# A change to a kernel

A Trainium2 kernel in raw Bass. Each change is traced through the code before it is run; then its result is given, and at the end why.

## The inputs

From the reference program:

~~~python
kernel_name = 'mk_decoder_preln_d2_seqx_r8_3070c4'
~~~

The reference program's inputs, by name, type and shape:

~~~text
x: float32 [4, 256, 256]
ctx_1024: float32 [4, 256, 128]
fside_BxSx2_0: float32 [4, 256, 2]
L0_attn_w_qkv: float32 [768, 256]
L0_attn_b_qkv: float32 [768]
L0_attn_w_out: float32 [256, 256]
L0_attn_b_out: float32 [256]
L0_xattn_Wq: float32 [128, 128]
L0_xattn_bq: float32 [128]
L0_xattn_Wk: float32 [128, 128]
L0_xattn_bk: float32 [128]
L0_ffn_weight1: bfloat16 [704, 256]
L0_ffn_weight2: bfloat16 [704, 256]
L0_ffn_weight3: bfloat16 [256, 704]
L1_attn_W_in: float32 [3080, 256]
L1_attn_conv_w: float32 [2560, 4]
L1_attn_conv_b: float32 [2560]
L1_attn_A: float32 [8]
L1_attn_D: float32 [8]
L1_attn_dt_bias: float32 [8]
L1_attn_norm_weight: float32 [512]
L1_attn_W_out: float32 [256, 512]
L1_xattn_Wq: float32 [256, 256]
L1_xattn_Wkv: float32 [128, 512]
L1_xattn_Wout: float32 [256, 256]
L1_xattn_bout: float32 [256]
L1_ffn_ln1_w: float32 [256]
L1_ffn_ln2_w: float32 [256]
L1_ffn_Wq: float32 [256, 4096]
L1_ffn_Wk: float32 [256, 512]
L1_ffn_Wv: float32 [256, 512]
L1_ffn_Wo: float32 [4096, 256]
L1_ffn_Wr: float32 [256, 32]
L1_ffn_expert_bias: float32 [32]
L1_ffn_Wg: float32 [32, 256, 128]
L1_ffn_Wu: float32 [32, 256, 128]
L1_ffn_Wd: float32 [32, 128, 256]
L1_ffn_Wsg: float32 [256, 128]
L1_ffn_Wsu: float32 [256, 128]
L1_ffn_Wsd: float32 [128, 256]
~~~

## The kernel

This version passes the check below. Parts that the changes do not touch are left out, as marked.

~~~python
from contextlib import ExitStack
import concourse.bass as bass
from concourse import mybir
F32 = mybir.dt.float32
BF16 = mybir.dt.bfloat16
F32R = mybir.dt.float32r
ALU = mybir.AluOpType
ACT = mybir.ActivationFunctionType
AX = mybir.AxisListType
P = 128
B = 4
S = 256
D = 256
T = B * S
NT = T // P
KD = D // P
BANK = 512
# ... lines 18 to 29 left out
        self.ident = self.sb("ident", [P, P])
        self.ones_row = self.sb("ones_row", [1, P])
        self.minus_half = self.sb("minus_half", [P, 64])
        self.ps = ctx.enter_context(nc.psum_tensor("ps", [P, 8, BANK], F32))
    def sb(self, name, shape, dt=F32, ctx=None):
        return (ctx or self.ctx).enter_context(self.nc.sbuf_tensor(name, shape, dt))
    def sem(self, name):
        self.sems.append(self.nc.alloc_semaphore(name=name))
        return self.sems[-1]
# ... lines 39 to 43 left out
    def __init__(self, core, name, ctx, src, banks, rms=False, out=None, outT=None, weight=None):
        self.core, self.src, self.banks, self.rms, self.weight = core, src, banks, rms, weight
# ... lines 46 to 57 left out
        self.s_turned = core.sem(name + "_pair_turned")
        self.s_T = core.sem(name + "_T_ready")
    def vector(self, e, src_ready=None):
        for t in range(NT):
            if src_ready is not None:
                src_ready(e, t)
            e.bn_stats(self.stats[:, t, :], self.src[:, t, :]).then_inc(self.s_stats, 1)
        for t in range(NT):
            e.wait_ge(self.s_stats, t + 1)
            e.bn_aggr(self.mv[:, t, :], self.stats[:, t, :]).then_inc(self.s_mv, 1)
        e.wait_ge(self.s_rstd, 1)
        for t in range(NT):
            if self.rms:
                e.tensor_scalar(self.out[:, t, :], self.src[:, t, :], self.rstd[:, t:t + 1], None,
                                ALU.mult).then_inc(self.s_n, 1)
            else:
                e.tensor_scalar(self.out[:, t, :], self.src[:, t, :], self.mv[:, t, 0:1],
                                self.rstd[:, t:t + 1], ALU.subtract, ALU.mult).then_inc(self.s_n, 1)
# ... lines 76 to 87 left out
    def tensor(self, e):
        for pair in range(NT // 2):
            e.wait_ge(self.s_n, 2 * pair + 2)
            if pair >= 2:
                e.wait_ge(self.s_T, pair - 1)
            bank = self.core.ps[:, self.banks[pair % 2], :].rearrange("p (k t) -> p k t", k=KD)
            for j in range(2):
                for k in range(KD):
                    mm = e.transpose(bank[:, k, j * P:(j + 1) * P],
                                     self.out[:, 2 * pair + j, k * P:(k + 1) * P], self.core.ident[:])
            mm.then_inc(self.s_turned, 1)
# ... lines 99 to 111 left out
def small_head_attention(core, tag, nh, w, io, rope):
    nc, ps = core.nc, core.ps
# ... lines 114 to 118 left out
    HV = 32
# ... lines 120 to 126 left out
    scale = float(hd) ** -0.5
    S_BANK, T_BANK, AV_BANK, G_BANK, RING_BANK = 0, 2, 4, 5, 6
# ... lines 129 to 149 left out
    with ExitStack() as ctx:
        sb = lambda n, s, dt=F32: core.sb(tag + n, s, dt, ctx)
        sem = lambda n: core.sem(tag + n)
# ... lines 153 to 158 left out
        ident16 = sb("ident16", [P, P], BF16)
# ... lines 160 to 163 left out
        raw = sb("raw", [P, 2, 2 * D])
        rest = sb("rest", [P, 2, 2 * D])
# ... lines 166 to 174 left out
        s_id, s_zero, s_ones = sem("ident16_ready"), sem("parts_set"), sem("value_ones_set")
# ... lines 176 to 208 left out
        bank = lambda r: ps[:, RING_BANK + r % 2, :]
# ... lines 210 to 224 left out
        block = ctx.enter_context(nc.Block())
# ... lines 226 to 246 left out
        def _(e):
# ... lines 248 to 270 left out
            for b in range(B):
# ... lines 272 to 279 left out
                if b == 0:
                    e.wait_ge(s_n, NT)
                    e.wait_ge(s_late, 32)
                    for t in range(NT):
                        ins = e.tensor_tensor(core.x[:, t, :], core.x[:, t, :], bo[:], ALU.add)
# ... lines 285 to 419 left out
        def _(e):
# ... lines 421 to 451 left out
            def copy_stack(b, c):
# ... lines 453 to 455 left out
                e.activation(stacks[0][0:HG * PITCH, 4 * c:4 * c + 4, b * S:(b + 1) * S], out[0:HG * PITCH],
                             ACT.Copy).then_inc(s_stk[0], 1)
# ... lines 458 to 486 left out
        def _(e):
# ... lines 488 to 493 left out
            def normalise(b):
                e.wait_ge(s_rstd, b + 1)
                for t in (2 * b, 2 * b + 1):
                    e.tensor_scalar(norm[:, t, :], core.x[:, t, :], mv[:, t, 0:1], rstd[:, t:t + 1],
                                    ALU.subtract, ALU.mult).then_inc(s_n, 1)
# ... lines 499 to 508 left out
            def divide(u):
                b, g = u // UPB, u % UPB
                e.wait_ge(s_gt, u + 1)
                sums = ps[:, G_BANK, 0:S].rearrange("p (j h c) -> p j h c", j=2, c=HV)
                e.reciprocal(rsum[:, u % 2], sums[:, :, :, hd]).then_inc(s_rs, 1)
# ... lines 514 to 517 left out
            def take(b, m):
# ... lines 519 to 532 left out
                else:
# ... lines 534 to 539 left out
                    else:
                        e.wait_ge(s_b, 48)
                        e.tensor_tensor(both(raw[:, 1, :]), both(bank(r)), bias, ALU.add).then_inc(s_raw[1], 1)
            def remainder(b, m):
                e.wait_ge(s_hi[m], b + 1)
                e.tensor_tensor(heads(rest[:, m, :]), heads(raw[:, m, :]), place(b, m, 0),
                                ALU.subtract).then_inc(s_rest[m], 1)
            def low(b, m):
                e.wait_ge(s_mid[m], b + 1)
                e.tensor_tensor(place(b, m, (5, 2)[m]), heads(rest[:, m, :]), place(b, m, (3, 1)[m]),
                                ALU.subtract).then_inc(s_lo[m], 1)
            def take_values(b):
# ... lines 552 to 556 left out
                of = bank(r).rearrange("p (k h c) -> p k h c", k=2, c=hd)
                if rope:
                    e.tensor_copy(out, of).then_inc(s_vc, 1)
                else:
                    e.wait_ge(s_b, 48)
                    e.tensor_tensor(out, of, bv[:].rearrange("p (h c) -> p h c", c=hd)[:, None, :, :]
                                    .to_broadcast([P, 2, nh, hd]), ALU.add).then_inc(s_vc, 1)
# ... lines 564 to 569 left out
            def add(b):
# ... lines 571 to 573 left out
                e.tensor_tensor(core.x[:, 2 * b:2 * b + 2, :], core.x[:, 2 * b:2 * b + 2, :],
                                bank(r).rearrange("p (j n) -> p j n", j=2), ALU.add).then_inc(s_add, 1)
# ... lines 576 to 582 left out
            if rope:
                e.wait_ge(s_pos, 16)
                arg = turns[:].rearrange("p n t (c i m) -> p n t c i m", c=2, i=2)
                for i in range(2):
                    for m in range(2):
                        f = ROPE_BASE ** (-i / 2)
                        e.tensor_scalar(arg[:, 0, :, :, i, m], pos[:], f, PI / 2, ALU.mult, ALU.add)
                        ins = e.tensor_scalar(arg[:, 1, :, :, i, m], pos[:], (2 * m - 1) * f, None, ALU.mult)
                ins.then_inc(s_rt, 1)
# ... lines 592 to 594 left out
                e.tensor_scalar(whole[:], whole[:], ROUND, -2 * PI, ALU.subtract, ALU.mult).then_inc(s_rt, 1)
# ... lines 596 to 600 left out
                e.tensor_scalar(trig_q[:], trig[:], scale, None, ALU.mult).then_inc(s_rt, 1)
                e.wait_ge(s_rt, 7)
            e.wait_ge(s_ones, 1)
# ... lines 604 to 630 left out
def stage_cross_0(core, d):
    nc, ps = core.nc, core.ps
    with ExitStack() as ctx:
        sb = lambda n, s, dt=F32: core.sb("x0_" + n, s, dt, ctx)
        sem = lambda n: core.sem("x0_" + n)
# ... lines 636 to 642 left out
        s_w, s_pj, s_pc = sem("weights_in"), sem("projection_ready"), sem("projection_copied")
# ... lines 644 to 646 left out
        s_out, s_x = sem("out_ready"), sem("x_added")
        block = ctx.enter_context(nc.Block())
        @block.sync
        def _(e):
            for dst, src in ((ctxT, "ctxT"), (wq, "x0_WqT"), (wk, "x0_WkT"), (bq, "x0_bq"), (bk, "x0_bk")):
                e.dma_start(dst[:], d[src]).then_inc(s_w, 16)
# ... lines 653 to 656 left out
        def _(e):
            e.wait_ge(s_w, 80)
# ... lines 659 to 672 left out
            def turn(b):
# ... lines 674 to 676 left out
                bank = ps[:, 4 + b % 2, :].rearrange("p (k q) -> p k q", k=2)
# ... lines 678 to 682 left out
            def mix(b):
# ... lines 684 to 692 left out
                mm.then_inc(s_out, 1)
# ... lines 694 to 711 left out
        def _(e):
            e.wait_ge(s_w, 80)
# ... lines 714 to 718 left out
            def normalise(b):
                e.wait_ge(s_ex, 2 * b + 2)
                e.reciprocal(rinv[:, b, :], rsum[:, b, :]).then_inc(s_ri, 1)
# ... lines 722 to 724 left out
                for j in range(2):
                    ins = e.tensor_scalar(attn[:, b % 2, j * S:(j + 1) * S], prob[:, b % 2, j * S:(j + 1) * S],
                                          rinv[:, b, j:j + 1], None, ALU.mult)
                ins.then_inc(s_an, 1)
            def copy_turned(b):
                e.wait_ge(s_tr, b + 1)
                if b >= 2:
                    e.wait_ge(s_out, b - 1)
                e.tensor_copy(attnT[:, b % 2, :], ps[:, 4 + b % 2, :]).then_inc(s_ev, 1)
            def add(b):
                e.wait_ge(s_out, b + 1)
# ... lines 736 to 747 left out
FF = 704
FT = (FF + P - 1) // P
NB = 64
NSB = 32
NG = D * FF // (NB * NSB)
GW = NB * NSB
NF4 = [-1.0, -0.6953125, -0.5234375, -0.39453125, -0.28515625, -0.1845703125, -0.09130859375, 0.0,
       0.07958984375, 0.1611328125, 0.24609375, 0.337890625, 0.44140625, 0.5625, 0.72265625, 1.0]
NF4_FROM = [-0.84375, -0.60546875, -0.45703125, -0.337890625, -0.234375, -0.1376953125, -0.04541015625,
            0.0400390625, 0.12060546875, 0.2041015625, 0.29296875, 0.390625, 0.50390625, 0.64453125, 0.86328125]
NF4_STEP = [b - a for a, b in zip(NF4, NF4[1:])]
RING4 = 4
TINY = 1e-30
class Nf4:
    def __init__(self, core, ctx, dram):
# ... lines 763 to 827 stand in the diff
            n += 1
            ins.then_inc(self.s_step, 1)
            e.wait_ge(self.s_step, n)
        wide = [NG, 3, NSB]
        per_group = lambda a: a[:, :, None].to_broadcast(wide)
        e.wait_ge(self.s_in, 48)
# ... lines 834 to 842 stand in the diff
        step(e.tensor_reduce(self.top[:], self.cen[:], AX.X, ALU.max, apply_absolute_value=True))
        step(e.tensor_scalar(self.topg[:], self.top[:], TINY, None, ALU.max))
        step(e.reciprocal(self.rtop[:], self.topg[:]))
        step(e.tensor_scalar(self.qf[:], self.rtop[:], 128.0, None, ALU.mult))
        step(e.reciprocal(self.rqf[:], self.qf[:]))
        step(e.tensor_tensor(self.q[:], self.cen[:], per_group(self.qf), ALU.mult))
        step(e.tensor_scalar(self.qr[:], self.q[:], ROUND, ROUND, ALU.add, ALU.subtract))
# ... lines 850 to 878 stand in the diff
        sb = lambda n, s, dt=F32: core.sb("f0_" + n, s, dt, ctx)
# ... lines 880 to 896 stand in the diff
        s_hh, s_hl = sem("h_high_ready"), sem("h_low_ready")
        s_o, s_x = sem("down_ready"), sem("x_added")
        block = ctx.enter_context(nc.Block())
# ... lines 900 to 948 stand in the diff
                    if i >= 2:
                        e.wait_ge(s_h, i - 1)
                    for m, s in ((0, s_a), (1, s_b)):
                        for k in range(KD):
                            for x in (xH, xL):
                                mm = e.matmul(ps[0:size(f), 2 * m + i % 2, :], upT[m][:, k, f * P:f * P + size(f)],
                                              x[:, k, half * BANK:(half + 1) * BANK],
# ... lines 956 to 961 stand in the diff
                for f in range(FT):
                    for a in (hH, hL):
                        mm = e.matmul(ps[:, 4 + t // 2, t % 2 * D:(t % 2 + 1) * D], a[0:size(f), f, t * P:(t + 1) * P],
                                      downT[0:size(f), f, :], start=(f == 0 and a is hH),
                                      stop=(f == FT - 1 and a is hL))
                if t % 2:
                    mm.then_inc(s_o, 1)
        @block.scalar
        def _(e):
# ... lines 971 to 976 stand in the diff
                    e.wait_ge(s_a, i + 1)
                    if i >= 2:
                        e.wait_ge(s_h, i - 1)
                    e.activation(gate[0:n, i % 2, :], ps[0:n, i % 2, :], ACT.Silu).then_inc(s_g, 1)
                if i >= 1:
                    half, f, n = (i - 1) // FT, (i - 1) % FT, size((i - 1) % FT)
                    e.wait_ge(s_h, i)
                    e.activation(hH[0:n, f, half * BANK:(half + 1) * BANK], h[0:n, (i - 1) % 2, :],
                                 ACT.Copy).then_inc(s_hh, 1)
# ... lines 986 to 1000 stand in the diff
                    e.wait_ge(s_g, i + 1)
                    e.wait_ge(s_b, i + 1)
                    if i >= 2:
                        e.wait_ge(s_hl, i - 1)
                    e.tensor_tensor(h[0:n, i % 2, :], gate[0:n, i % 2, :], ps[0:n, 2 + i % 2, :],
                                    ALU.mult).then_inc(s_h, 1)
                if i >= 1:
                    half, f, n = (i - 1) // FT, (i - 1) % FT, size((i - 1) % FT)
                    e.wait_ge(s_hh, i)
                    e.tensor_tensor(hL[0:n, f, half * BANK:(half + 1) * BANK], h[0:n, (i - 1) % 2, :],
                                    hH[0:n, f, half * BANK:(half + 1) * BANK].bitcast(F32),
                                    ALU.subtract).then_inc(s_hl, 1)
# ... lines 1013 to 1016 left out
NHM = 8
HM = 64
# ... lines 1019 to 1023 left out
TAPS = 4
def stage_mamba_1(core, d):
    nc, ps = core.nc, core.ps
    with ExitStack() as ctx:
        sb = lambda n, s, dt=F32: core.sb("m1_" + n, s, dt, ctx)
        sem = lambda n: core.sem("m1_" + n)
# ... lines 1030 to 1037 left out
        after = sb("after", [P, P])
# ... lines 1039 to 1046 left out
        steps = sb("steps", [P, 2, 3, P])
# ... lines 1048 to 1054 left out
        s_w = sem("weights_in")
# ... lines 1056 to 1069 left out
        block = ctx.enter_context(nc.Block())
        @block.sync
        def _(e):
            for dst, src in ((a_row, "m1_A"), (d_row, "m1_D")):
                e.dma_start(dst[:], d[src].partition_broadcast(P)).then_inc(s_w, 16)
            for dst, src in LOADS:
                e.dma_start(dst[:], d[src]).then_inc(s_w, 16)
# ... lines 1077 to 1079 left out
        def _(e):
# ... lines 1081 to 1083 left out
            with e.Fori(0, B) as b:
                for h in range(NHM):
                    e.wait_ge(s_e, b * NHM + (max(0, h - 1) + 1))
                    rows = a_dt[:, bass.ds(b * 2, 2), h:h + 1]
# ... lines 1088 to 1097 left out
        def _(e):
            norm.tensor(e)
            e.wait_ge(s_w, N_W)
# ... lines 1101 to 1188 left out
        def _(e):
            norm.scalar(e)
            e.wait_ge(s_w, N_W)
# ... lines 1192 to 1194 left out
            e.activation(mag[:], mag[:], ACT.Exp, scale=-1.0).then_inc(s_dtv, 1)
# ... lines 1196 to 1207 left out
            for c in range(CT + 2):
                if c < CT:
# ... lines 1210 to 1212 left out
                    e.activation(acc[:, c % 2, :], ps[:, 2 * (c % 2):2 * (c % 2) + 2, :].rearrange("p a n -> p (a n)"),
                                 ACT.Identity, bias=conv_b[:, c:c + 1],
                                 scale=conv_w[:, c, TAPS - 1:TAPS]).then_inc(s_t3, 1)
                if 1 <= c <= CT:
                    silu(c - 1)
                if 2 <= c < XT + 2:
                    for half in range(2):
                        e.wait_ge(s_xt, 2 * (c - 2) + half + 1)
                        e.activation(xs[:, 4 * half:4 * half + 4, (c - 2) * P:(c - 1) * P],
                                     ps[:, 5 + half, :].rearrange("p (t n) -> p t n", n=P),
                                     ACT.Copy).then_inc(s_xs, 1)
# ... lines 1224 to 1238 left out
            for t in range(NT):
                e.wait_ge(s_yt, t + 1)
                for c in range(XT):
                    e.activation(yT[:, c, t * P:(t + 1) * P], ps[:, t % 2, c * P:(c + 1) * P], ACT.Copy,
                                 scale=nw[:, c:c + 1]).then_inc(s_yT, 1)
        @block.vector
        def _(e):
            norm.vector(e)
            e.wait_ge(s_w, N_W)
            e.wait_ge(s_dt, 1)
            raw = ps[:, 7, 0:NT * NHM]
# ... lines 1250 to 1252 left out
            e.scalar_tensor_tensor(dt[:], raw, 0.0, pos_part[:], ALU.max, ALU.add).then_inc(s_xd, 1)
            e.wait_ge(s_xd, 1)
            e.tensor_tensor(a_dt[:], dt[:].rearrange("p (t h) -> p t h", h=NHM),
                            a_row[:, None, :].to_broadcast([P, NT, NHM]), ALU.mult).then_inc(s_dtv, 1)
            for c in range(CT):
                seqs = lambda a: a.rearrange("p (b t) -> p b t", b=B)
                sums = seqs(acc[:, c % 2, :])
                chan = seqs(ps[:, 2 * (c % 2):2 * (c % 2) + 2, :].rearrange("p a n -> p (a n)"))
                for back in range(1, TAPS):
                    if back == 1:
                        e.wait_ge(s_t3, c + 1)
                    else:
                        e.wait_ge(s_cv, 3 * c + back - 1)
# ... lines 1266 to 1270 left out
            for t in range(NT):
                xt = xs[:, t, :].rearrange("p (h c) -> p h c", h=NHM)
                ins = e.tensor_tensor(xdt[:, t, :].rearrange("p (h c) -> p h c", h=NHM), xt,
                                      dt[:, t * NHM:(t + 1) * NHM, None].to_broadcast([P, NHM, HM]), ALU.mult)
            ins.then_inc(s_xd, 1)
            for t in range(NT):
                xt = xs[:, t, :].rearrange("p (h c) -> p h c", h=NHM)
                ins = e.tensor_tensor(xt, xt, d_row[:, :, None].to_broadcast([P, NHM, HM]), ALU.mult)
            ins.then_inc(s_xs, 1)
# ... lines 1280 to 1325 left out
def stage_attention_1(core, d):
    nc, ps, res = core.nc, core.ps, core.res
# ... lines 1328 to 1345 left out
    with ExitStack() as ctx:
        sb = lambda n, s, dt=F32: core.sb("a1_" + n, s, dt, ctx)
        sem = lambda n: core.sem("a1_" + n)
# ... lines 1349 to 1363 left out
        ident16, mask16, ones16 = sb("ident16", [P, P], BF16), sb("mask16", [P, P], BF16), sb("ones16", [P, P], BF16)
        ones = sb("ones", [P, 32])
        pick32, pick = sb("pick32", [P, 4, P]), sb("pick", [P, 4, P], F32R)
# ... lines 1367 to 1370 left out
        raw = sb("raw", [P, 2, BANK])
# ... lines 1372 to 1377 left out
        s_wk, s_wv, s_rot, s_mask, s_pick = (sem(n) for n in ("wk_in", "wv_in", "rot_in", "mask_in", "pick_in"))
# ... lines 1379 to 1390 left out
        s_sum, s_inv, s_ih, s_is = sem("sums"), sem("inverses"), sem("inverses_high"), sem("inverses_split")
        s_bc, s_over = sem("inverses_spread"), sem("inverses_copied")
        s_av, s_o, s_oh, s_ol = (sem(n) for n in ("values_summed", "o_ready", "o_high", "o_low"))
        s_out, s_add = sem("projected"), sem("added")
        block = ctx.enter_context(nc.Block())
# ... lines 1396 to 1490 left out
        def _(e):
# ... lines 1492 to 1500 left out
            def turn(b):
# ... lines 1502 to 1504 left out
                bank = ps[:, b % 2, :].rearrange("p (k t) -> p k t", k=KD)
# ... lines 1506 to 1585 left out
            def sums(m):
# ... lines 1587 to 1600 left out
            def spread(s):
# ... lines 1602 to 1667 left out
        def _(e):
# ... lines 1669 to 1678 left out
            def h_high(b):
                e.wait_ge(s_tn, b + 1)
                bank = ps[:, b % 2, :].rearrange("p (k t) -> p k t", k=KD)
                for k in range(KD):
                    ins = e.activation(hH[:, k, seq(b)], bank[:, k, :], ACT.Copy, scale=ln1[:, k:k + 1])
# ... lines 1684 to 1693 left out
            def shifts(n):
# ... lines 1695 to 1697 left out
                for j in range(2):
                    for t in range(2):
                        ins = e.activation(shift[:, n % 2, 2 * j + t, :], core.ident[:], ACT.Copy,
                                           scale=nmax[:, n % 2, j, t:t + 1])
# ... lines 1702 to 1764 left out
        def _(e):
# ... lines 1766 to 1782 left out
            def h_low(b):
                e.wait_ge(s_hh, b + 1)
                bank = ps[:, b % 2, :].rearrange("p (k t) -> p k t", k=KD)
                for k in range(KD):
                    ins = e.scalar_tensor_tensor(hL[:, k, seq(b)], bank[:, k, :], ln1[:, k:k + 1],
# ... lines 1788 to 1811 left out
            def inverses(m):
                e.wait_ge(s_sum, m + 1)
                if m >= 2:
                    e.wait_ge(s_is, m - 1)
                e.reciprocal(inv[:, m % 2, :], ps[:, P1_SHORT, S:2 * S]).then_inc(s_inv, 1)
# ... lines 1817 to 1850 left out
            e.wait_ge(s_pick, 32)
# ... lines 1852 to 1864 left out
NE = 32
TOPK = 8
SLOTS = 4
def stage_moe_1(core, d):
    nc, ps, res = core.nc, core.ps, core.res
    with ExitStack() as ctx:
        sb = lambda n, s, dt=F32: core.sb("e1_" + n, s, dt, ctx)
        sem = lambda n: core.sem("e1_" + n)
# ... lines 1873 to 1876 left out
        score, key, rest = sb("score", [P, NT, NE]), sb("key", [P, NT, NE]), sb("rest", [P, NT, NE])
# ... lines 1878 to 1888 left out
        s_w, s_sc, s_sg = sem("router_in"), sem("router_product"), sem("router_scores")
        s_st, s_tw, s_wt, s_sp = sem("router_step"), sem("weights_turned"), sem("wT_ready"), sem("wT_stored")
# ... lines 1891 to 1897 left out
        block = ctx.enter_context(nc.Block())
# ... lines 1899 to 1902 left out
        def _(e):
            for dst, src in ((rn.weight, "ln2"), (wr, "wr")):
                e.dma_start(dst[:], d[src]).then_inc(s_w, 16)
            e.dma_start(bias[:], d["expert_bias"].partition_broadcast(P)).then_inc(s_w, 16)
            for s in range(SLOTS):
                e.dma_start(we[:, s, :], d["experts"][s]).then_inc(s_we[s], 16)
            e.wait_ge(s_wt, 3)
# ... lines 1910 to 1923 left out
        def _(e):
            e.memset(wT[:], 1.0).then_inc(s_wt, 1)
# ... lines 1926 to 1928 left out
            def weights_low(i, s):
                e.wait_ge(s_wh, i * SLOTS + (s + 1))
                slot = s % SLOTS
                e.tensor_tensor(weL[:, slot, :], we[:, slot, :], weH[:, slot, :].bitcast(F32),
                                ALU.subtract).then_inc(s_wl, 1)
# ... lines 1934 to 1950 left out
        def _(e):
            rn.tensor(e)
            e.wait_ge(s_w, 48)
# ... lines 1954 to 1964 left out
            e.wait_ge(s_wt, 3)
            def up(i, s):
# ... lines 1967 to 1985 left out
            def down(i, s, first, last):
# ... lines 1987 to 2004 left out
        def _(e):
            e.wait_ge(s_w, 48)
# ... lines 2007 to 2015 left out
            def weights_high(i, s):
                e.wait_ge(s_we[s % SLOTS], i * 16 + (16 + 16 * (s // SLOTS)))
                e.activation(weH[:, s % SLOTS, :], we[:, s % SLOTS, :], ACT.Copy).then_inc(s_wh, 1)
            def act_high(i, s, half):
                e.wait_ge(s_act, i * (2 * SLOTS) + (2 * s + half + 1 + 1))
                e.activation(actH[:, s % 2, half * BANK:(half + 1) * BANK], act[:, half, :],
                             ACT.Copy).then_inc(s_ah, 1)
# ... lines 2023 to 2035 left out
        def _(e):
# ... lines 2037 to 2040 left out
            e.tensor_tensor(tL[:], tT[:], tH[:].bitcast(F32), ALU.subtract).then_inc(s_tl, 1)
            n = 0
            def step(ins):
                nonlocal n
                n += 1
                ins.then_inc(s_st, 1)
                e.wait_ge(s_st, n)
# ... lines 2048 to 2059 left out
            e.wait_ge(s_wt, 1)
            for half in range(2):
                e.wait_ge(s_tw, half + 1)
                e.tensor_copy(wT[0:NE, half * BANK:(half + 1) * BANK], ps[0:NE, 3 + half, :]).then_inc(s_wt, 1)
# ... lines 2064 to 2073 left out
            def act_low(i, s, half):
                h = slice(half * BANK, (half + 1) * BANK)
                e.wait_ge(s_ah, i * (2 * SLOTS) + (2 * s + half + 1))
                e.tensor_tensor(actL[:, s % 2, h], act[:, half, :], actH[:, s % 2, h].bitcast(F32),
                                ALU.subtract).then_inc(s_al, 1)
# ... lines 2079 to 2096 left out
def load_stage(core, dram):
    x = dram["x"].rearrange("(t p) d -> p t d", p=P)
    with ExitStack() as ctx:
        s_in = core.sem("x_and_ident_in")
        s_set = core.sem("constants_set")
        block = ctx.enter_context(core.nc.Block())
        @block.sync
        def _(e):
            e.dma_start(core.x[:], x).then_inc(s_in, 16)
            e.dma_start(core.ident[:], dram["ident"]).then_inc(s_in, 16)
            e.wait_ge(s_in, 32)
# ... lines 2108 to 2112 left out
def store_stage(core, dram):
    with ExitStack() as ctx:
        s_out = core.sem("x_out")
        block = ctx.enter_context(core.nc.Block())
        @block.sync
        def _(e):
            e.dma_start(dram["out"].rearrange("(t p) d -> p t d", p=P), core.x[:]).then_inc(s_out, 16)
            e.wait_ge(s_out, 16)
# ... lines 2121 to 2133 left out
        core = Core(nc, ctx)
# ... lines 2135 to 2137 left out
def constants(np, bf16):
    p = np.arange(P)
    c = {"ident": np.eye(P, dtype=np.float32)}
    le = (p[:, None] <= p[None, :]).astype(np.float32)
    ones = np.ones((P, P), np.float32)
    c["tri"] = np.concatenate([le, ones], 1)
    c["after"] = (p[:, None] > p[None, :]).astype(np.float32)
    c["causal3"] = np.concatenate([le, ones, le], 1)
    c["mask16_causal"] = np.where(p[:, None] < p[None, :], -1e9, 0.0).astype(bf16)
    half = P // 2
    freq = ROPE_BASE ** (-(np.arange(half, dtype=np.float64) / half))
    angle = np.concatenate([freq, freq])[:, None] * np.arange(S)[None, :]
    sign = np.where(p < half, 1.0, -1.0)[:, None]
    cos, sin = np.cos(angle), np.sin(angle) * sign
    c["rot"] = np.stack([cos * P ** -0.5, sin * P ** -0.5, cos, sin], 1).astype(np.float32)
# ... lines 2153 to 2158 stand in the diff
    import concourse.bacc as bacc
    from concourse.bass_utils import run_bass_kernel_spmd as run
    a = {k: np.asarray(v) for k, v in inputs.items()}
    by_rows = lambda m: np.ascontiguousarray(m.reshape(-1, P, m.shape[-1]).transpose(1, 0, 2))
    columns = lambda v: np.ascontiguousarray(v.reshape(-1, P).T)
    heads = lambda m: m.reshape(KD, P, NQ, P).transpose(2, 1, 0, 3)
    by_heads = lambda m: np.ascontiguousarray(np.concatenate([heads(m), heads(m)[:1]]))
    inner = lambda m: m.reshape(m.shape[0], KD, P, P).transpose(0, 2, 1, 3).reshape(m.shape[0], P, KD * P)
    flat = lambda m: np.ascontiguousarray(m.reshape(-1, m.shape[-1]))
    arrays = {
        "x": flat(a["x"]),
        "ctxT": np.ascontiguousarray(flat(a["ctx_1024"]).T),
# ... lines 2171 to 2177 left out
        "x0_bq": a["L0_xattn_bq"].reshape(P, 1), "x0_bk": a["L0_xattn_bk"].reshape(P, 1),
        "ffn_w": np.stack([a[f"L0_ffn_weight{m}"].reshape(NG, GW) for m in (1, 2, 3)]),
        "m1_winT": by_rows(a["L1_attn_W_in"].T), "m1_woT": by_rows(a["L1_attn_W_out"].T),
        "m1_conv_w": by_rows(a["L1_attn_conv_w"]), "m1_conv_b": columns(a["L1_attn_conv_b"]),
        "m1_nw": columns(a["L1_attn_norm_weight"]), "m1_dt_bias": a["L1_attn_dt_bias"].reshape(1, NHM),
        "m1_A": a["L1_attn_A"], "m1_D": a["L1_attn_D"],
        "ln1": columns(a["L1_ffn_ln1_w"]), "ln2": columns(a["L1_ffn_ln2_w"]),
        "a1_wk": by_rows(a["L1_ffn_Wk"]), "a1_wv": by_rows(a["L1_ffn_Wv"]), "a1_wo": by_rows(a["L1_ffn_Wo"]),
        "a1_wq": by_heads(a["L1_ffn_Wq"]),
        "wr": by_rows(a["L1_ffn_Wr"]), "expert_bias": a["L1_ffn_expert_bias"],
        "experts": np.concatenate([
# ... lines 2189 to 2194 stand in the diff
    nc = bacc.Bacc("TRN2", target_bir_lowering=False, num_devices=1)
    dram = {n: nc.dram_tensor("in_" + n, v.shape, mybir.dt.from_np(v.dtype), kind="ExternalInput").ap()
# ... lines 2197 to 2203 stand in the diff
~~~

## The check

Each version is built for the chip and then run in the instruction-level simulator with its race detector on. The run must end, and the outputs must be finite and agree with the reference within bounds. A version can fail by a data race, a semaphore race, a deadlock, NaN or inf, wrong values, a read of memory that it has not written, or a refusal by the build. The simulator fills memory that was never written with NaN and refuses most reads of bytes that still belong to an earlier tile.

## Change 1, to the kernel above

~~~diff
--- before.py
+++ after.py
@@ -763,65 +763,137 @@
         sb = lambda n, s, dt=BF16: core.sb("nf4_" + n, s, dt, ctx)
         self.core, self.dram = core, dram
         self.raw = sb("raw", [NG, 3, GW])
-        self.scaled = sb("scaled", [NG, 3, GW])
-        self.steps = sb("steps", [NG, RING4, GW])
-        self.wout = sb("wout", [NG, 3, GW])
+        self.turned = [sb("up0", [P, 4, 4 * NG]), sb("up1", [P, 4, 4 * NG]), sb("down", [P, 3, BANK])]
+        self.scaled = [sb("scaled0", [P, 4, 4 * NG]), sb("scaled1", [P, 4, 4 * NG]), sb("scaled2", [P, 3, BANK])]
+        self.spread = [sb("spread0", [P, 4, 4 * NG]), sb("spread1", [P, 4, 4 * NG]), sb("spread2", [P, 3, BANK])]
+        self.back = self.scaled
+        self.steps = sb("steps", [P, RING4, 3 * BANK])
         self.s1 = sb("s1", [NG, 3, NSB], F32)
         self.s1g = sb("s1g", [NG, 3, NSB], F32)
-        self.r1 = sb("r1", [NG, 3, NSB], F32)
-        self.zero = sb("zero", [NG, 3, NSB], F32)
+        self.pack = sb("pack", [NG, 3, NSB, 3], F32)
+        self.rows = sb("rows", [P, KD, 33], F32)
+        self.turnedU, self.turnedU16 = sb("packT", [96, 2, NG], F32), sb("packT16", [96, 2, NG])
+        self.turnedD, self.turnedD16 = sb("rowsT", [33, D], F32), sb("rowsT16", [33, D])
+        self.pickU, self.pickU16 = sb("pickU", [96, 16, P], F32), sb("pickU16", [96, 2, 16, P])
+        self.pickD, self.pickD16 = sb("pickD", [33, FT, P], F32), sb("pickD16", [33, 2, FT, P])
+        self.ident16 = sb("ident16", [P, P])
         self.sums = sb("sums", [NG, 3], F32)
         self.ones = sb("ones", [NG, NG], F32)
         self.mean = sb("mean", [NG, 3])
-        self.mean32 = sb("mean32", [NG, 3], F32)
         self.cen = sb("cen", [NG, 3, NSB])
         self.top = sb("top", [NG, 3], F32)
         self.topg = sb("topg", [NG, 3], F32)
         self.rtop = sb("rtop", [NG, 3], F32)
         self.qf = sb("qf", [NG, 3])
-        self.qf32 = sb("qf32", [NG, 3], F32)
         self.rqf = sb("rqf", [NG, 3], F32)
         self.q = sb("q", [NG, 3, NSB])
         self.qr = sb("qr", [NG, 3, NSB], F32)
         self.deq = sb("deq", [NG, 3, NSB])
         self.scale = sb("scale", [NG, 3, NSB])
-        self.s_in = core.sem("nf4_weights_in")
+        self.s_in, self.s_pick, self.s_turned = core.sem("nf4_rows_in"), core.sem("nf4_picks_in"), core.sem("nf4_turned_in")
         self.s_step = core.sem("nf4_step_done")
-        self.s_ones = core.sem("nf4_ones_set")
+        self.s_ones = core.sem("nf4_constants_set")
         self.s_sum = core.sem("nf4_sums_ready")
         self.s_mean = core.sem("nf4_mean_ready")
+        self.s_pack = core.sem("nf4_scalers_packed")
+        self.s_out, self.s_rows = core.sem("nf4_scalers_out"), core.sem("nf4_scalers_in_rows")
+        self.s_packT, self.s_copied = core.sem("nf4_scalers_turned"), core.sem("nf4_scalers_copied")
+        self.s_inv, self.s_scaled = core.sem("nf4_inverses_spread"), core.sem("nf4_scaled")
+        self.s_spread, self.s_spreadc = core.sem("nf4_scales_spread"), core.sem("nf4_scales_copied")
         self.s_put = core.sem("nf4_step_in_buffer")
         self.s_added = core.sem("nf4_step_added")
         self.s_w = core.sem("nf4_weights_back")
-        self.s_stored = core.sem("nf4_weights_stored")
-    def sync_load(self, e):
+    def sync(self, e):
         for m in range(3):
             e.dma_start(self.raw[:, m, :], self.dram["ffn_w"][m]).then_inc(self.s_in, 16)
-    def sync_store(self, e):
+        e.dma_start(self.pickU[:], self.dram["nf4_pickU"]).then_inc(self.s_pick, 16)
         for m in range(3):
-            e.wait_ge(self.s_w, m + 1)
-            e.dma_start(self.dram["ffn_deq"][m], self.wout[:, m, :]).then_inc(self.s_stored, 16)
+            e.dma_start(self.turned[m][:], self.dram[f"ffn_turned{m}"]).then_inc(self.s_turned, 16)
+        e.dma_start(self.pickU16[:], self.dram["nf4_pickU16"]).then_inc(self.s_pick, 16)
+        e.dma_start(self.pickD[:], self.dram["nf4_pickD"]).then_inc(self.s_pick, 16)
+        e.dma_start(self.pickD16[:], self.dram["nf4_pickD16"]).then_inc(self.s_pick, 16)
+        e.wait_ge(self.s_pack, 1)
+        e.dma_start(self.dram["nf4_scalers"].rearrange("(g n) -> g n", g=NG),
+                    self.pack[:, 2].rearrange("g b t -> g (b t)")).then_inc(self.s_out, 16)
+        e.wait_ge(self.s_out, 16)
+        e.dma_start(self.rows[:], self.dram["nf4_scalers"].rearrange("(k p n) -> p k n", k=KD, p=P))\
+            .then_inc(self.s_rows, 16)
     def gpsimd(self, e):
         e.memset(self.ones[:], 1.0).then_inc(self.s_ones, 1)
-    def tensor(self, e, bank):
-        e.wait_ge(self.s_ones, 1)
+        e.tensor_copy(self.ident16[:], self.core.ident[:]).then_inc(self.s_ones, 1)
+    def banks(self, m):
+        return (4, 4, 3)[m], (4 * NG, 4 * NG, BANK)[m]
+    def tensor(self, e, mean_bank):
+        ps, ident = self.core.ps, self.core.ident
+        e.wait_ge(self.s_ones, 2)
         e.wait_ge(self.s_sum, 1)
-        e.matmul(self.core.ps[0:NG, bank, 0:3], self.ones[:], self.sums[:], start=True, stop=True)\
+        e.matmul(ps[0:NG, mean_bank, 0:3], self.ones[:], self.sums[:], start=True, stop=True)\
             .then_inc(self.s_mean, 1)
-    def tensor_sums(self, e, ident16):
+        e.wait_ge(self.s_pack, 1)
+        for m in range(2):
+            mm = e.transpose(ps[0:96, mean_bank, m * NG:(m + 1) * NG], self.pack[:, m].rearrange("g b t -> g (b t)"),
+                             ident[0:NG, 0:NG])
+        mm.then_inc(self.s_packT, 1)
+        def each(m, t):
+            if m < 2:
+                for i in range(16):
+                    pick = self.pickU[:, i, :] if t == 0 else self.pickU16[:, t - 1, i, :]
+                    yield pick, (self.turnedU if t == 0 else self.turnedU16)[:, m, :], i // 4, slice(i % 4 * NG, (i % 4 + 1) * NG)
+            else:
+                for f in range(FT):
+                    pick = self.pickD[:, f, :] if t == 0 else self.pickD16[:, t - 1, f, :]
+                    yield pick, (self.turnedD if t == 0 else self.turnedD16)[:], f // 2, slice(f % 2 * D, (f % 2 + 1) * D)
+        def inverses(m):
+            if m == 2:
+                e.wait_ge(self.s_rows, 16)
+                for k in range(KD):
+                    mm = e.transpose(ps[0:33, 3, k * P:(k + 1) * P], self.rows[:, k, :], ident[:])
+                mm.then_inc(self.s_packT, 1)
+            e.wait_ge(self.s_copied, (2, 2, 4)[m])
+            for pick, of, bank, a in each(m, 0):
+                mm = e.matmul(ps[:, bank, a], pick, of, start=True, stop=True)
+            mm.then_inc(self.s_inv, 1)
+        def scales(m):
+            e.wait_ge(self.s_scaled, m + 1)
+            for pick, of, bank, a in each(m, 1):
+                mm = e.matmul(ps[:, bank, a], pick, of, start=True, stop=True)
+            mm.then_inc(self.s_spread, 1)
+        e.wait_ge(self.s_pick, 64)
+        inverses(0)
         for m in range(3):
-            if m == 2:
-                e.wait_ge(self.s_w, 1)
+            n, width = self.banks(m)
+            if m >= 1:
+                e.wait_ge(self.s_w, m)
             for k in range(15):
-                n = 15 * m + k
-                e.wait_ge(self.s_put, n + 1)
-                for c in range(GW // BANK):
-                    mm = e.matmul(self.core.ps[0:NG, self.first_bank(m) + c, :], ident16[0:NG, 0:NG],
-                                  self.steps[:, n % RING4, c * BANK:(c + 1) * BANK], start=(k == 0), stop=(k == 14))
+                i = 15 * m + k
+                if k == 14:
+                    for pick, of, bank, a in each(m, 2):
+                        e.matmul(ps[:, 4 + bank, a], pick, of, start=False, stop=False, skip_group_check=True)
+                e.wait_ge(self.s_put, i + 1)
+                for c in range(n):
+                    mm = e.matmul(ps[:, 4 + c, 0:width], self.ident16[:], self.steps[:, i % RING4, c * width:(c + 1) * width],
+                                  start=(k == 0), stop=(k == 14), skip_group_check=True)
                 mm.then_inc(self.s_added, 1)
-    def first_bank(self, m):
-        return (4, 0, 4)[m]
-    def vector(self, e, bank):
+                if k == 4:
+                    scales(m)
+                if k == 9 and m < 2:
+                    e.wait_ge(self.s_spreadc, m + 1)
+                    inverses(m + 1)
+    def scalar_copies(self, e, m, mean_bank):
+        e.wait_ge(self.s_packT, 1 if m < 2 else 2)
+        if m < 2:
+            of = self.core.ps[0:96, mean_bank, 0:2 * NG].rearrange("p (m g) -> p m g", m=2)
+            out = self.turnedU, self.turnedU16
+        else:
+            of = self.core.ps[0:33, 3, 0:D]
+            out = self.turnedD, self.turnedD16
+        for tile in out:
+            e.activation(tile[:], of, ACT.Copy).then_inc(self.s_copied, 1)
+    def scalar_spread(self, e, m):
+        n, width = self.banks(m)
+        e.wait_ge(self.s_spread, m + 1)
+        e.activation(self.spread[m][:], self.core.ps[:, 0:n, 0:width], ACT.Copy).then_inc(self.s_spreadc, 1)
+    def vector_scalers(self, e, bank):
         n = 0
         def step(ins):
             nonlocal n
@@ -834,9 +906,9 @@
         step(e.tensor_reduce(self.s1[:], self.raw[:].rearrange("g m (b c) -> g m b c", c=NB), AX.X, ALU.max,
                              apply_absolute_value=True))
         e.tensor_reduce(self.sums[:], self.s1[:], AX.X, ALU.add).then_inc(self.s_sum, 1)
-        e.tensor_scalar(self.zero[:], self.s1[:], 0.0, None, ALU.is_equal)
+        e.tensor_scalar(self.pack[:, :, :, 2], self.s1[:], 0.0, None, ALU.is_equal)
         step(e.tensor_scalar(self.s1g[:], self.s1[:], TINY, None, ALU.max))
-        e.reciprocal(self.r1[:], self.s1g[:])
+        e.reciprocal(self.pack[:, :, :, 0], self.s1g[:])
         e.wait_ge(self.s_mean, 1)
         step(e.tensor_scalar(self.mean[:], self.core.ps[0:NG, bank, 0:3], 1.0 / (NG * NSB), None, ALU.mult))
         step(e.tensor_tensor(self.cen[:], self.s1[:], per_group(self.mean), ALU.subtract))
@@ -850,29 +922,31 @@
         step(e.tensor_scalar(self.qr[:], self.qr[:], -128.0, 127.0, ALU.max, ALU.min))
         step(e.tensor_tensor(self.deq[:], self.qr[:], per_group(self.rqf), ALU.mult))
         step(e.tensor_tensor(self.scale[:], self.deq[:], per_group(self.mean), ALU.add))
-        blocks = lambda a: a.rearrange("g (b c) -> g b c", c=NB)
-        def find(m):
-            per_block = lambda a: a[:, m, :, None].to_broadcast([NG, NSB, NB])
-            s = self.scaled[:, m, :]
-            step(e.tensor_tensor(blocks(s), blocks(self.raw[:, m, :]), per_block(self.r1), ALU.mult))
-            step(e.tensor_tensor(blocks(s), blocks(s), per_block(self.zero), ALU.subtract))
-            for k in range(15):
-                i = 15 * m + k
-                if i >= RING4:
-                    e.wait_ge(self.s_added, i - RING4 + 1)
-                side = (ALU.is_lt, -NF4_STEP[k]) if NF4[k + 1] <= 0 else (ALU.is_ge, NF4_STEP[k])
-                e.tensor_scalar(self.steps[:, i % RING4, :], s, NF4_FROM[k], side[1], side[0],
-                                ALU.mult).then_inc(self.s_put, 1)
-        def scale(m):
-            e.wait_ge(self.s_added, 15 * (m + 1))
-            entries = self.core.ps[0:NG, self.first_bank(m):self.first_bank(m) + 4, :].rearrange("g a n -> g (a n)")
-            e.tensor_tensor(blocks(self.wout[:, m, :]), blocks(entries),
-                            self.scale[:, m, :, None].to_broadcast([NG, NSB, NB]), ALU.mult).then_inc(self.s_w, 1)
+        e.tensor_copy(self.pack[:, :, :, 1], self.scale[:]).then_inc(self.s_pack, 1)
+    def vector_entries(self, e):
         for m in range(4):
             if m < 3:
-                find(m)
+                n, width = self.banks(m)
+                e.wait_ge(self.s_turned, 48)
+                e.wait_ge(self.s_inv, m + 1)
+                e.tensor_tensor(self.scaled[m][:], self.turned[m][:], self.core.ps[:, 0:n, 0:width],
+                                ALU.mult).then_inc(self.s_scaled, 1)
+                e.wait_ge(self.s_scaled, m + 1)
             if m >= 1:
-                scale(m - 1)
+                n, width = self.banks(m - 1)
+                e.wait_ge(self.s_added, 15 * m)
+                e.wait_ge(self.s_spreadc, m)
+                e.tensor_tensor(self.back[m - 1][:], self.core.ps[:, 4:4 + n, 0:width], self.spread[m - 1][:],
+                                ALU.mult).then_inc(self.s_w, 1)
+            if m < 3:
+                n, width = self.banks(m)
+                for k in range(15):
+                    i = 15 * m + k
+                    if i >= RING4:
+                        e.wait_ge(self.s_added, i - RING4 + 1)
+                    side = (ALU.is_lt, -NF4_STEP[k]) if NF4[k + 1] <= 0 else (ALU.is_ge, NF4_STEP[k])
+                    e.tensor_scalar(self.steps[:, i % RING4, 0:n * width], self.scaled[m][:].rearrange("p c n -> p (c n)"),
+                                    NF4_FROM[k], side[1], side[0], ALU.mult).then_inc(self.s_put, 1)
 def stage_ffn_0(core, d):
     nc, ps = core.nc, core.ps
     with ExitStack() as ctx:
@@ -880,17 +954,13 @@
         sem = lambda n: core.sem("f0_" + n)
         nf4 = Nf4(core, ctx, d)
         norm = Norm(core, "f0_ln", ctx, core.x, (0, 1))
-        ident16 = sb("ident16", [P, P], BF16)
-        up = [sb(f"up{m}", [P, FT, D], BF16) for m in range(2)]
-        down = sb("down", [P, KD, FF], BF16)
         upT = [sb(f"upT{m}", [P, KD, FF], F32R) for m in range(2)]
         downT = sb("downT", [P, FT, D], F32R)
         xH, xL = sb("x_high", [P, KD, T], F32R), sb("x_low", [P, KD, T], F32R)
         gate = sb("gate", [P, 2, BANK])
         h = sb("h", [P, 2, BANK])
         hH, hL = sb("h_high", [P, FT, T], F32R), sb("h_low", [P, FT, T], F32R)
-        s_id, s_nat = sem("ident16_ready"), sem("rows_in")
-        s_wt, s_wc = sem("weights_turned"), sem("weightsT_ready")
+        s_wc = sem("weights_wide")
         s_a, s_b = sem("gate_in_ready"), sem("up_ready")
         s_g, s_h = sem("gate_ready"), sem("h_ready")
         s_xh, s_xl = sem("x_high_ready"), sem("x_low_ready")
@@ -900,49 +970,22 @@
         full = FF // P
         rest = FF - full * P
         size = lambda f: P if f < full else rest
-        UNITS = [(m, k) for m in range(2) for k in range(KD)] + [(2, f) for f in range(FT)]
         @block.sync
         def _(e):
-            nf4.sync_load(e)
-            nf4.sync_store(e)
-            e.wait_ge(nf4.s_stored, 48)
-            for m in range(2):
-                rows = d["ffn_deq"][m].rearrange("g n -> (g n)").rearrange("(f n) -> f n", n=D)
-                e.dma_start(up[m][:, 0:full, :],
-                            rows[0:full * P, :].rearrange("(f p) n -> p f n", p=P)).then_inc(s_nat, 16)
-                e.dma_start(up[m][0:rest, full, :], rows[full * P:FF, :]).then_inc(s_nat, 16)
-            rows = d["ffn_deq"][2].rearrange("g n -> (g n)").rearrange("(f n) -> f n", n=FF)
-            e.dma_start(down[:], rows.rearrange("(k p) n -> p k n", p=P)).then_inc(s_nat, 16)
+            nf4.sync(e)
         @block.gpsimd
         def _(e):
             nf4.gpsimd(e)
-            e.tensor_copy(ident16[:], core.ident[:]).then_inc(s_id, 1)
             norm.gpsimd(e)
             e.wait_ge(s_xh, 1)
             e.tensor_tensor(xL[:], norm.outT[:], xH[:].bitcast(F32), ALU.subtract).then_inc(s_xl, 1)
         @block.tensor
         def _(e):
             norm.tensor(e)
-            nf4.tensor(e, 3)
-            e.wait_ge(s_id, 1)
             norm.wait_T(e)
-            nf4.tensor_sums(e, ident16)
-            e.wait_ge(s_nat, 80)
-            for i, (m, u) in enumerate(UNITS):
-                if i >= 4:
-                    e.wait_ge(s_wc, i - 3)
-                bank = ps[:, 2 + i % 4, :].bitcast(BF16)
-                if m < 2:
-                    for f in range(FT):
-                        mm = e.transpose(bank[:, f * P:f * P + size(f)], up[m][0:size(f), f, u * P:(u + 1) * P],
-                                         ident16[0:size(f), 0:size(f)])
-                else:
-                    for k in range(KD):
-                        mm = e.transpose(bank[0:size(u), k * P:(k + 1) * P], down[:, k, u * P:u * P + size(u)],
-                                         ident16[:])
-                mm.then_inc(s_wt, 1)
+            nf4.tensor(e, 2)
             e.wait_ge(s_xl, 1)
-            e.wait_ge(s_wc, len(UNITS))
+            e.wait_ge(s_wc, 2)
             i = 0
             for half in range(2):
                 for f in range(FT):
@@ -956,6 +999,7 @@
                                               start=(k == 0 and x is xH), stop=(k == KD - 1 and x is xL))
                         mm.then_inc(s, 1)
                     i += 1
+            e.wait_ge(s_wc, 3)
             for t in range(NT):
                 if t % 4 == 0:
                     e.wait_ge(s_hl, (t // 4 + 1) * FT)
@@ -971,6 +1015,18 @@
             norm.scalar(e)
             norm.wait_T(e)
             e.activation(xH[:], norm.outT[:], ACT.Copy).then_inc(s_xh, 1)
+            nf4.scalar_copies(e, 0, 2)
+            nf4.scalar_spread(e, 0)
+            nf4.scalar_spread(e, 1)
+            nf4.scalar_copies(e, 2, 2)
+            for m in range(2):
+                e.wait_ge(nf4.s_w, m + 1)
+                e.activation(upT[m][:].rearrange("p k f -> p (k f)"), nf4.back[m][:].rearrange("p c n -> p (c n)"),
+                             ACT.Copy).then_inc(s_wc, 1)
+            nf4.scalar_spread(e, 2)
+            e.wait_ge(nf4.s_w, 3)
+            e.activation(downT[:].rearrange("p f n -> p (f n)"), nf4.back[2][:].rearrange("p c n -> p (c n)"),
+                         ACT.Copy).then_inc(s_wc, 1)
             for i in range(2 * FT + 1):
                 n = size(i % FT)
                 if i < 2 * FT:
@@ -986,15 +1042,8 @@
         @block.vector
         def _(e):
             norm.vector(e)
-            nf4.vector(e, 3)
-            for i, (m, u) in enumerate(UNITS):
-                e.wait_ge(s_wt, i + 1)
-                bank = ps[:, 2 + i % 4, :].bitcast(BF16)
-                if m < 2:
-                    ins = e.tensor_copy(upT[m][:, u, :], bank[:, 0:FF])
-                else:
-                    ins = e.tensor_copy(downT[0:size(u), u, :], bank[0:size(u), 0:D])
-                ins.then_inc(s_wc, 1)
+            nf4.vector_scalers(e, 2)
+            nf4.vector_entries(e)
             for i in range(2 * FT + 1):
                 if i < 2 * FT:
                     n = size(i % FT)
@@ -2153,6 +2202,16 @@
     block = np.arange(4)[None, :, None]
     c["pick"] = np.broadcast_to((p[:, None, None] // 32 == block) & (p[:, None, None] % 32 < 2), (P, 4, P)).astype(np.float32)
     c["odd"] = np.where(p % 32 == 1, -1.0, 0.0).astype(np.float32).reshape(P, 1)
+    hidden = np.arange(FF).reshape(NG, 8).T.reshape(-1)
+    i, t, row = np.arange(16)[:, None], np.arange(3)[:, None, None, None], np.arange(96)[:, None, None]
+    block = 4 * (i % 8) + 2 * (i // 8) + p[None, :] // 64
+    pickU = (row == 3 * block[None, None] + t).astype(np.float32) * np.array([1, 1, -1])[:, None, None, None]
+    of = np.full(FT * P, -9)
+    of[:FF] = hidden // NB
+    pickD = (row[:33] == 3 * of.reshape(FT, P)[None, None] + t).astype(np.float32) * np.array([1, 1, -1])[:, None, None, None]
+    c["nf4_pickU"], c["nf4_pickD"] = pickU[0].astype(np.float32), pickD[0].astype(np.float32)
+    c["nf4_pickU16"] = np.ascontiguousarray(pickU[1:].transpose(1, 0, 2, 3)).astype(bf16)
+    c["nf4_pickD16"] = np.ascontiguousarray(pickD[1:].transpose(1, 0, 2, 3)).astype(bf16)
     return c
 def kernel(**inputs):
     import numpy as np
@@ -2189,6 +2248,12 @@
             np.concatenate([inner(a["L1_ffn_Wg"]), inner(a["L1_ffn_Wu"]), a["L1_ffn_Wd"]], 2),
             np.concatenate([inner(a["L1_ffn_Wsg"][None]), inner(a["L1_ffn_Wsu"][None]), a["L1_ffn_Wsd"][None]], 2)]),
     }
+    by_hidden = lambda m: m.reshape(NG, 8, m.shape[-1]).transpose(1, 0, 2).reshape(FF, m.shape[-1])
+    for m in range(2):
+        turned = by_hidden(a[f"L0_ffn_weight{m + 1}"]).T
+        arrays[f"ffn_turned{m}"] = np.ascontiguousarray(turned.reshape(KD, P, FF).transpose(1, 0, 2)).reshape(P, 4, 4 * NG)
+    turned = np.pad(by_hidden(a["L0_ffn_weight3"].T), ((0, FT * P - FF), (0, 0)))
+    arrays["ffn_turned2"] = np.ascontiguousarray(turned.reshape(FT, P, D).transpose(1, 0, 2)).reshape(P, 3, BANK)
     for name in ("L1_xattn_Wq", "L1_xattn_Wkv", "L1_xattn_Wout", "L1_xattn_bout"):
         arrays[name] = np.ascontiguousarray(a[name])
     arrays.update(constants(np, a["L0_ffn_weight1"].dtype))
@@ -2197,7 +2262,7 @@
             for n, v in arrays.items()}
     dram["out"] = nc.dram_tensor("out", (T, D), F32, kind="ExternalOutput").ap()
     dram["token_weights"] = nc.dram_tensor("token_weights", (NE + 1, T), F32).ap()
-    dram["ffn_deq"] = nc.dram_tensor("ffn_deq", (3, NG, GW), BF16).ap()
+    dram["nf4_scalers"] = nc.dram_tensor("nf4_scalers", (3 * NG * NSB,), F32).ap()
     decoder_kernel(nc, dram)
     r = run(nc, [{"in_" + n: v for n, v in arrays.items()}], core_ids=[0])
     return r.results[0]["out"].reshape(B, S, D)
~~~

### Trace

1. Hunks in order.
 - `Nf4.__init__`: new `turned`, `scaled`, `spread`, `back = self.scaled`, `pack`, `rows`, turned and pick tiles, and new semaphores.
 - `sync`: loads, plus the `nf4_scalers` bounce through DRAM.
 - `gpsimd`: adds `ident16`, so `s_ones` reaches 2.
 - `tensor`: mean and pack transposes in bank 2, `inverses` and `scales` in banks 0-3, step sums in banks 4-7.
 - `scalar_copies`, `scalar_spread`, `vector_scalers` and `vector_entries` are new.
 - `stage_ffn_0`: old turning removed. `s_wc` now counts three ScalarE copies, and PE waits `s_wc` 2, later 3.
 - Host: pick constants, `ffn_turned0..2`, and `nf4_scalers` in place of `ffn_deq`.

2. Layout, up weights. NG = 256*704/2048 = 88, so 4*NG = 352 and 4*352 = 1408 = KD*FF. Column (8k+j)*88+g holds weight[8g+j, 128k+p], whose flat address is 2048g + 256j + 128k + p. Its block is 4j + 2k + p//64. `block = 4 * (i % 8) + 2 * (i // 8) + p // 64` with i = 8k+j agrees. Each bank gets four slices of 88 columns, under 512.

3. Layout, down weight. Flat address d*704+h gives block 11d + h//64. `nf4_scalers` has 88*96 = 8448 = 256*33 elements, so row d holds 11 blocks times 3 values. `pickD` row 3*(h//64)+t selects the right one. Padding uses -9, matches no row and yields zeros, so all 128 partitions of `downT` are written. The hidden order j*88+g is shared by `upT` columns and `downT` rows, and the sum over hidden does not depend on it.

4. Does the zero-block rule survive? Formerly scaled was 0 - 1 = -1, giving entry -1. Now the entry sum is 0, and at k = 14 `pickU16[:, 1]`, sign -1, adds -1. `start=False` accumulates where the k = 0 matmul set bits over all of `width`. The value is kept. 1/TINY = 1e30 stays finite in bf16, and 0 times it is 0.

5. Space. Nf4: `raw` 12288, `turned`, `scaled` and `spread` 3*8704 = 26112, `steps` 12288, picks 22528, turned tiles 2592, the rest about 4 KB, so about 80 KB. Stage tiles: 11264 + 6144 + 16384 + 8192 + 49152 = 91136. Taking `out` and `outT` of the norm at 8192 each and core `x` and `res` alike gives near 205000 of about 212,800 bytes. Some of those allocations are left out, so the total is an estimate; no refusal follows from it.

6. Scalers. `pack` columns 2 and 0 are written on VectorE without their own waits, followed by many `step` waits on later VectorE instructions, then column 1 with `s_pack`. `cen`, `scale` and the rest keep their steps. The mean read of bank 2 precedes `s_pack`, and the pack transposes wait `s_pack` 1. `scalar_copies(0)` raises `s_copied` to 2, and `inverses(0)` waits 2 before overwriting bank 2. That hazard is ordered.

7. DMA counts. `s_in` 48, `s_pick` 4*16 = 64 against `wait_ge(self.s_pick, 64)`, `s_turned` 48 against 48. The DRAM bounce waits `s_out` 16 before reading back, and PE waits `s_rows` 16. All are full totals.

8. m = 0 by hand.
 - `inverses(0)` gives `s_inv` 1. VectorE writes `scaled[0]`, `s_scaled` 1, then puts 0..14, each from the fifth waiting `s_added` i-3.
 - PE sums k = 0..4, then `scales(0)` after `s_scaled` 1, so the inverse read is over. At k = 9 it waits `s_spreadc` 1, and `inverses(1)` follows.
 - VectorE at m = 1 writes `scaled[1]`, waits `s_added` 15 and `s_spreadc` 1, writes `back[0]`, `s_w` 1.
 `back[0]` aliases `scaled[0]`, but `s_added` 15 implies all fifteen puts finished. PE's m = 1 sums wait `s_w` 1 before rewriting banks 4-7.

9. Deadlock question at m = 1. PE at k = 9 waits `s_spreadc` 2, transposes into bank 3, `s_packT` 2, then waits `s_copied` 4. ScalarE's order is spread 0, spread 1, `scalar_copies(2)`, so it delivers. It then waits `s_w` 1 and 2. `s_w` 2 needs `s_inv` 3, `s_added` 30 and `s_spreadc` 2, none of which needs spread 2. No cycle. The pick matmuls of `inverses(2)` use banks 0-2, away from bank 3.

10. m = 2 and the hand-over to the matmuls. PE runs `scales(2)` at k = 4, writing the block scales into banks 0-2, with `s_spread` 3. Their reader is `nf4.scalar_spread(e, 2)` on ScalarE, reading `ps[:, 0:3, 0:512]`. It stands after the loop whose second activation raises `s_wc` to 2. Which wait keeps PE from reusing banks 0-2 until that read ends? For m = 0 and 1 it was `wait_ge(self.s_spreadc, m + 1)`, guarded by `if k == 9 and m < 2`, so m = 2 has none.

11. After k = 14 of m = 2, PE waits only `s_xl` 1 and `e.wait_ge(s_wc, 2)`. At i = 0 the `i >= 2` wait is skipped, and PE writes `ps[0:size(f), 2 * m + i % 2, :]`: bank 0 for the gate, bank 2 for the up product. At i = 1 it writes banks 1 and 3. Could an indirect chain order spread 2 earlier?
 - `s_xl` comes from `xH`, long before.
 - `s_wc` 2 is raised by the ScalarE instruction before the spread.
 - `s_put` 45 comes from VectorE at m = 2, having waited `s_spreadc` 2 and `s_added` up to 42.
 - `s_spreadc` 3 is first waited for in VectorE's m = 3 trip. That feeds `s_w` 3 and `s_wc` 3, which PE awaits only before the down products.
 - `s_h` 1 does sit behind that trip, but gates PE only from i = 2.
 No chain exists. All wait lines of this stretch are printed.

12. Consequence. The ScalarE read of banks 0-2 and the PE writes of banks 0, 2 and 1 share bank and quadrants with no order. The Trainium skill's PSUM page says any TensorE write beside a ScalarE read of one bank and quadrant collides and must be semaphore-guarded. Typical timing may let the spread finish during the last VectorE puts, so values may come out right; ordering is absent all the same.

13. Remaining places. Banks 4-7 are read by VectorE for `back[2]` before `s_wc` 3, and the down products wait 3. Banks 0 and 1 from the norm sit behind `norm.wait_T(e)`, whose body is left out. The ScalarE wide copies read `back[m]` after `s_w` m+1, and nothing rewrites it.

14. Weighing. Layouts, counts and progress hold. One fault stands: the last spread of scales is unordered with the first gate and up matmuls in banks 0-2. A race detector that follows semaphores should report it; wrong values are only possible on unusual timing. The forecast is a data race.

Verdict before the run: it fails with a data race (chance of passing: 8 in 100).

### Result

The version failed with a data race.

~~~text
PsumBankConflict: PSUM bank conflict (core 0): PE WRITE(ps) and the earlier Activation READ(ps) both use PSUM bank 0, partitions 0-31, and nothing orders them: the earlier instruction is Activation instruction #150 and engine PE is only synchronized with Activation instructions through #149.
Prior Instruction I-2854 : ACT Activation wait:S[nf4_scales_spread]>=3 out=[dt.bfloat16@nf4_spread2_set:[[1536, 128], [1, 1536]]] in=[dt.float32@ps_set:[[4096, 128], [1, 1536]], 0, 1, 0] func=ActivationFunctionType.Copy  update:S[nf4_scales_copied]++1
Current Instruction I-2622 :  PE Matmult wait:S[f0_weights_wide]>=2 out=[dt.float32@ps_set:[[4096, 128], [1, 512]]] in=[dt.float32r@f0_x_high_set:[[2048, 128], [1, 512]], dt.float32r@f0_upT0_set:[[1408, 128], [1, 128]]] start_tensor_calc=True stop_tensor_calc=False tile_size=(128, 128) tile_position=(0, 0) 
~~~

## Trying a fix

Steps 10 and 11 found this fault. Activation #150, I-2854, is the third spread; `s_wc` 2 covers Activation only through #149. PE's I-2622 overwrites bank 0 unordered. PE must await `nf4.s_spreadc` 3 before its first gate matmul; that wait also covers banks 1 and 2.

~~~diff
--- before.py
+++ after.py
@@ -987,4 +987,5 @@
             e.wait_ge(s_xl, 1)
             e.wait_ge(s_wc, 2)
+            e.wait_ge(nf4.s_spreadc, 3)
             i = 0
             for half in range(2):
~~~

The third increment of `s_spreadc` comes from the spread that reads banks 0-2, so every gate and up write now follows it. The spread needs `s_spread` 3, raised by PE earlier, and ScalarE's preceding waits end at `s_w` 2, so no cycle arises. No tile or count changes. The remaining risk is a second fault hidden by the first, in values or in left-out lines; a pass is likely. Chance of passing: 86 in 100.

The patched version passed the check.

The pass confirms that the added wait closes the reported race and that it deadlocks nothing; the patched version was not run on a chip. The patch cures the fault, since the third spread's own count now precedes the first gate product. It gives up only the overlap between that spread and the first gate and up matmuls, which was the fault. No printed line shows another place to mend.

## Why change 1 failed

The rule comes from the message and from the Trainium skill's PSUM page: two engines on one bank and quadrant must be ordered by a semaphore. Before the change, PE waited `s_wc` at `len(UNITS)`, raised by the last VectorE copy out of the turning banks. On a chip an overlap would raise the collision error and can corrupt the ScalarE read, and a matmul that lands first replaces the scales.

The trace in hindsight. The forecast was right. Steps 10 and 11 decided it, with the missing wait and the search for an indirect chain. The patched version's pass bears out the layouts, the space and the absence of a deadlock. It settles the -1 for zero blocks only if the inputs hold such a block, which is not shown; step 4 rests on its reading of the code. Step 5 was an estimate over left-out allocations, and step 13 rested in part on the left-out `norm.wait_T`. Two numbers are false, and neither bears on the verdict. Step 11 says that the put with `s_put` 45 had waited `s_added` up to 42, but for i = 44 the wait is i - RING4 + 1 = 41. Step 13 says that VectorE reads banks 4-7 for `back[2]`, but with n = 3 it reads banks 4-6; bank 7 was last read for `back[1]`, before `s_w` 2.

To carry over. When a PSUM evacuation is split off to another engine, check after the last trip of the loop that the next writer of those banks is ordered after that evacuation, for instance by the evacuation's own count or by the count of a later compute instruction of that engine. A count from an earlier instruction of the same engine does not cover it.
